# A change to a kernel

A Trainium2 kernel in raw Bass. Each change is traced through the code before it is run; then its result is given, and at the end why.

## The inputs

From the reference program:

~~~python
kernel_name = 'mk_gnn_ffn_d1_gnn_r8_59fa8b'
~~~

The reference program's inputs, by name, type and shape:

~~~text
x: float32 [6250, 256]
src: int32 [200000]
dst: int32 [200000]
L0_gnn_Wp: float32 [256, 256]
L0_gnn_a_src: float32 [1, 8, 32]
L0_gnn_a_trg: float32 [1, 8, 32]
L0_gnn_Wskip: float32 [256, 256]
L0_gnn_bias: float32 [256]
L0_ffn_Wr: float32 [256, 8]
L0_ffn_br: float32 [8]
L0_ffn_ln_g: float32 [8, 256]
L0_ffn_ln_b: float32 [8, 256]
L0_ffn_W1: float32 [8, 256, 1024]
L0_ffn_b1: float32 [8, 1024]
L0_ffn_W2: float32 [8, 1024, 256]
L0_ffn_b2: float32 [8, 256]
~~~

## The kernel

This version passes the check below. Parts that the changes do not touch are left out, as marked.

~~~python
from contextlib import ExitStack
import concourse.bass as bass
from concourse import mybir
F32 = mybir.dt.float32
F32R = mybir.dt.float32r
BF16 = mybir.dt.bfloat16
I32 = mybir.dt.int32
U32 = mybir.dt.uint32
ALU = mybir.AluOpType
ACT = mybir.ActivationFunctionType
X = mybir.AxisListType.X
P = 128
N, D = 6250, 256
E = 200000
H, FO = 8, 32
NX, HID = 8, 1024
# ... lines 17 to 19 left out
NP = 125
NT = N // NP
NODE_PARTS = (slice(0, 112), slice(112, NP))
KD = D // P
ROW = D + H
SUB = 128
SET = 4
G = 2 * SET
ROUND = 8
STEPS_A_ROUND = ROUND * SET // G
BUF = 4
Q = 4
EROW = Q * SUB
NSUB = -(-E // SUB)
STEPS = STEPS_A_ROUND * -(-NSUB // (STEPS_A_ROUND * G))
IT = STEPS // STEPS_A_ROUND
AHEAD = 3
EC = -(-E // (P * EROW))
# ... lines 38 to 44 stand in the diff
PASSES = -(-N // NP)
WHOLE = 1.5 * 2 ** 23
BY_TABLE = "the chip's own tables hold it, clamped to this range"
TOK = 256
HALF = TOK // P
JH = HID // P
CAP = -(-(N + TOK) // TOK) * TOK
FILL = TOK
XROW = D + 1
def tile(t, n=NP):
    return bass.ds(t * n, n)
def value_of(engine, count):
    return engine.snap(engine.to_reg(count))
def m_v(mv, t):
    return mv[:, bass.ds(t, 1), :].rearrange("p a k -> p (a k)")
# ... lines 60 to 65 stand in the diff
        def sb(name, shape, dt=F32):
            return ctx.enter_context(nc.sbuf_tensor(name, shape, dt))
        banks = ctx.enter_context(nc.psum_tensor("banks", [P, 8, 512], F32))
        bank = [banks[:, k, :] for k in range(8)]
        m = dict(
            banks=banks,
            iota=sb("iota", [P, P]), iota_p=sb("iota_p", [P, 1]), ident=sb("ident", [P, P]),
            lower=sb("lower", [P, P]), ones=sb("ones", [P, P]), zero16=sb("zero16", [P, ROW], BF16),
            begun=ctx.enter_context(nc.semaphore("begun")),
            cap_row=sb("cap_row", [P, NX]), ident_r=sb("ident_r", [P, P], F32R),
            acc=sb("acc", [NP, NT + 2, ROW]), neg_bound=sb("neg_bound", [P, 1]),
            ln_eps=sb("ln_eps", [P, 1]), eps=sb("eps", [P, 1]),
            gaps=sb("gaps", [NP, NT]), warm=[sb(f"warm{k}", [P, 1]) for k in range(3)], weights=sb("weights", [NP, NT, 2]),
            result_row=sb("result_row", [NP, NT, 2]), counts=sb("counts", [1, NX, 4], I32),
            br=sb("br", [NP, NX]), wr=sb("wr", [P, KD, NX]),
        )
        with ExitStack() as edge_ctx:
            def esb(name, shape, dt=F32):
                return edge_ctx.enter_context(nc.sbuf_tensor(name, shape, dt))
            m.update(src_tab=esb("src_tab", [P, COLS], I32), dst_tab=esb("dst_tab", [P, COLS]),
                     place_tab=esb("place_tab", [P, (STEPS + AHEAD) * G]), key_tab=esb("key_tab", [P, (STEPS + AHEAD) * G]),
# ... lines 87 to 96 stand in the diff
def find_keys(nc, m, step, settle):
    def by_step(t):
        return t[:, 0:(STEPS + AHEAD) * G].rearrange("p (s g) -> p s g", g=G)
    key, inside = m["key_tab"], m["inside_tab"]
    step(nc.vector.tensor_tensor(by_step(key), by_step(m["dst_tab"]),
                                 m["base_tab"][:].unsqueeze(2).to_broadcast([P, STEPS + AHEAD, G]), ALU.subtract))
# ... lines 103 to 109 left out
def edge_tables(nc, m, bank, src, dst):
    with ExitStack() as ctx:
        def sb(name, shape, dt=F32):
            return ctx.enter_context(nc.sbuf_tensor(name, shape, dt))
        def sem(name):
            return ctx.enter_context(nc.semaphore(name))
        raw = {"src": sb("src_raw", [P, EC, EROW], I32), "dst": sb("dst_raw", [P, EC, EROW], I32)}
        rows = {"src": sb("src_rows", [P, EC, EROW]), "dst": sb("dst_rows", [P, EC, EROW])}
        lowest, highest = sb("lowest", [P, EC]), sb("highest", [P, EC])
        ends = sb("ends", [P, 2, EC, P])
        top = sb("step_top", [P, STEPS])
# ... lines 121 to 124 left out
        pe_input, turned = sem("pe_input"), sem("turned")
# ... lines 126 to 128 left out
        iota, ident = m["iota"], m["ident"]
# ... lines 130 to 153 left out
        def _(dve):
# ... lines 155 to 178 left out
            last = rows["dst"][:, EC - 1, :]
# ... lines 180 to 210 left out
            step(nc.vector.tensor_copy(m["passes"][:], span_int[0:1, :]))
# ... lines 212 to 229 left out
        def _(pe):
            pe.wait_ge(consts, 5)
            for c in range(EC):
                for k, name in enumerate(("dst", "src")):
# ... lines 234 to 237 left out
                    for j in range(Q):
                        mm = nc.tensor.transpose(bank[2 * (c % 2) + k][:, j * P:(j + 1) * P],
                                                 rows[name][:, c, j * P:(j + 1) * P], ident[:])
                    mm.then_inc(turned, 1)
            for k in range(2):
                pe.wait_ge(pe_input, k + 3)
                for c in range(EC):
                    mm = nc.tensor.matmul(bank[4 + k][:, c * P:(c + 1) * P], ends[:, k, c, :], ident[:],
                                          start=True, stop=True)
                mm.then_inc(pe_step, 1)
        @block.scalar
        def _(act):
            for c in range(EC):
                act.wait_ge(turned, 2 * c + 2)
# ... lines 252 to 259 stand in the diff
        def sem(name):
# ... lines 261 to 289 stand in the diff
                sp.sem_clear(done)
            sp.dma_start(wp[:], Wp.rearrange("(c p) d -> p c d", p=P)).then_inc(w_loaded, 16)
            sp.dma_start(wskip[:], Wskip.rearrange("(c p) d -> p c d", p=P)).then_inc(w_loaded, 16)
# ... lines 293 to 364 stand in the diff
            nc.vector.tensor_tensor(parts[2], st_rest[:], parts[1], ALU.subtract)
            dve.wait_ge(max_pe, 1)
            nc.vector.tensor_reduce(bound[0:2, 0:1], bank[6][0:2, 0:NP], X, ALU.max).then_inc(max_step, 1)
            dve.wait_ge(max_pe, 2)
            nc.vector.tensor_copy(bound[:, 1:2], bank[7][:, 0:1]).then_inc(max_step, 1)
            dve.wait_ge(max_step, 3)
            nc.vector.tensor_scalar(top[:, 0:1], bound[:, 1:2], SLOPE, None, ALU.mult).then_inc(max_step, 1)
            dve.wait_ge(max_step, 4)
            nc.vector.tensor_tensor(top[:, 1:2], top[:, 0:1], bound[:, 1:2], ALU.max).then_inc(max_step, 1)
            dve.wait_ge(max_step, 5)
# ... lines 375 to 380 stand in the diff
                for c in range(KD):
                    nc.tensor.transpose(bank[3 * k][:, c * P:(c + 1) * P], wp[:, c, at], m["ident"][:])
                    nc.tensor.transpose(bank[3 * k + 1][:, c * P:(c + 1) * P], wskip[:, c, at], m["ident"][:])
                if k == 0:
                    pe.wait_ge(heads, 2 * H)
                for c in range(KD):
# ... lines 387 to 416 stand in the diff
            nc.tensor.matmul(bank[7][:, 0:1], m["ones"][0:2, :], bound[0:2, 0:1], start=True,
                             stop=True).then_inc(max_pe, 1)
        @block.scalar
        def _(act):
# ... lines 421 to 464 stand in the diff
        def sem(name):
            return ctx.enter_context(nc.semaphore(name))
        def sems(name, n=BUF):
# ... lines 468 to 474 stand in the diff
        target, raw_score, score = (tiles(s, [P, SET, H]) for s in ("target", "raw_score", "score"))
        weighed = sb("weighed", [P, BUF * SET, ROW])
# ... lines 477 to 487 stand in the diff
            "added", "scored", "factor_ready", "exp_ready", "weigh_done", "sum_done"))
        st_picked, st_ready, acc_added, max_masked, max_kept = (sems(s, 2) for s in (
# ... lines 490 to 495 stand in the diff
            _, (passes,) = nc.values_load_multi_w_load_instructions(
                m["passes"][0:1, 0:1], engines=[engine.engine], min_val=1, max_val=PASSES)
            with engine.Fori(0, passes) as w:
                with engine.Fori(0, IT) as it:
                    body(nc.s_assert_within(engine.snap(w * IT + it), 0, PASSES * IT,
                                            skip_runtime_bounds_check_because=BY_TABLE), it, w)
                if after:
                    after(w)
            return nc.s_assert_within(engine.snap(passes * IT), IT, PASSES * IT,
                                      skip_runtime_bounds_check_because=BY_TABLE)
        def counts(engine, c, n):
            values = [value_of(engine, 2 * c + q + 1) for q in range(n)]
            return lambda s: values[s // BUF]
        @block.gpsimd
# ... lines 510 to 528 stand in the diff
                for k in range(BUF):
                    pool.wait_ge(weigh_done[k], used)
                nc.gpsimd.inc_swdge_sem(gathered, [16 * SET * 2 * IT] * BUF, mode="sub")
                pool.sem_inc(forgotten, 1)
            over_passes(pool, body, forget_gathers)
        @block.tensor
        def _(pe):
            def turn(s, copied, compared):
                if copied is not None:
                    pe.wait_ge(turn_copied[(s - 2) % BUF], copied)
                pe.wait_ge(onehot_ready[s % BUF], compared)
                for i in range(SET):
                    mm = nc.tensor.matmul(turn_bank[s % 2][:, i * P:(i + 1) * P], onehot16[s % ROUND][:, i, :],
                                          ident16[:], start=True, stop=True)
                mm.then_inc(turned[s % BUF], 1)
            def target_scores(s, count, read):
                pe.wait_ge(turn_copied[s % BUF], count)
                pe.wait_ge(st_ready[s // 2 % 2], count)
                if read is not None:
                    pe.wait_ge(reduced[(s - 2) % BUF], read)
                for i in range(SET):
                    mm = nc.tensor.matmul(z[s % 2][:, i, :], onehot_t[s % BUF][:, i * P:(i + 1) * P],
                                          st_w[s // 2 % BUF][:], start=True, stop=True)
                mm.then_inc(z_ready[s % BUF], 1)
            def sums(u, now, weighed_count):
                k = u % BUF
                if u % 2 == 0:
                    pe.wait_ge(acc_added[u // 2 % 2], now)
                pe.wait_ge(exp_ready[k], now)
                pe.wait_ge(weigh_done[k], weighed_count)
                for i in range(SET):
                    mm = nc.tensor.matmul(acc_bank[u // 2 % 2][:, 0:ROW], onehot[u][:, i, :],
# ... lines 561 to 572 stand in the diff
                    pe.sem_inc(sum_done[k], 1)
            nc.tensor.matmul(acc_bank[1][:, 0:ROW], m["zero16"][:, 0:P], m["zero16"][:], start=True, stop=True
                             ).then_inc(sum_done[BUF - 1], 1)
            pe.wait_ge(peak_dve, 3)
            turn(0, None, 1)
# ... lines 578 to 583 left out
            nc.tensor.transpose(bank[4][0:1, 0:P], top[:], m["ident"][:]).then_inc(peak_pe, 1)
            pe.wait_ge(peak_dve, 5)
            nc.tensor.matmul(bank[5][:, 0:1], m["ones"][0:1, :], peak[:], start=True, stop=True).then_inc(peak_pe, 1)
        @block.vector
        def _(dve):
# ... lines 589 to 596 left out
            def pick(s, it, tile_of, count):
                q, b = s % 2, s % BUF
                col = STEPS_A_ROUND * it + 1 + s
                st = [m["st_parts"][:, bass.ds(t, 1), :].rearrange("p a k -> p (a k)") for t in (tile_of, tile_of + 1)]
                nc.vector.tensor_scalar(st_pick[q][:], st[1], m["nextt"][:, bass.ds(col, 1)], None, ALU.mult
                                        ).then_inc(st_picked[q], 1)
                dve.wait_ge(st_picked[q], count)
                nc.vector.scalar_tensor_tensor(st_w[b][:], st[0], m["upper"][:, bass.ds(col, 1)], st_pick[q][:],
                                               ALU.mult, ALU.add).then_inc(st_ready[q], 1)
            def reduce(s, count):
                dve.wait_ge(z_ready[s % BUF], count)
                nc.vector.tensor_reduce(target[s % BUF][:], z_parts[s % 2], X, ALU.add).then_inc(reduced[s % BUF], 1)
            def add(u, now, landed):
                k = u % BUF
                dve.wait_ge(reduced[k], now)
                dve.wait_ge(gathered[k], landed)
                nc.vector.tensor_tensor(raw_score[k][:], rows[k][:, :, D:ROW], target[k][:], ALU.add
                                        ).then_inc(added[k], 1)
                dve.wait_ge(added[k], now)
# ... lines 616 to 648 left out
            def body(c, it, w):
                at = counts(dve, c, 4)
                landed = [value_of(dve, 16 * SET * (2 * it + q + 1)) for q in range(2)]
                tile_of = tiles_of_steps(STEPS_A_ROUND * it, 7)
                for u in range(ROUND):
                    add(u, at(u), landed[u // BUF])
                    reduce(u + 1, at(u + 5))
                    if u % 2:
                        accumulate((u - 3) // 2 % 2, STEPS_A_ROUND * it + (u - 1) // 2, tile_of[(u - 1) // 2],
                                   at(u + 2), at(u - 1))
                    else:
                        pick(u // 2 + 2, it, tile_of[u // 2 + 3], at(u + 4))
                    compare(u + 5, it, at(u + 1))
                    weigh(u, at(u))
                    if u % 2:
                        largest(u, it, at(u), at(u + 1))
# ... lines 665 to 685 left out
            nc.vector.tensor_copy(ident16[:], m["ident"][:]).then_inc(peak_dve, 1)
# ... lines 687 to 696 left out
            count = over_passes(dve, body, next_windows)
            (last,) = tiles_of_steps(0, 1)
            accumulate(1, 0, last, value_of(dve, 2 * count + 1), value_of(dve, 2 * count + 1))
            nc.vector.tensor_reduce(top[:], runmax[:].rearrange("p k h -> p (k h)"), X, ALU.max).then_inc(peak_dve, 1)
            dve.wait_ge(peak_pe, 1)
            nc.vector.tensor_reduce(peak[:], bank[4][0:1, 0:P], X, ALU.max).then_inc(peak_dve, 1)
            dve.wait_ge(peak_pe, 2)
# ... lines 704 to 709 stand in the diff
                nc.scalar.copy(onehot_t[s % BUF][:], turn_bank[s % 2][:]).then_inc(turn_copied[s % BUF], 1)
            def exponentials(u, now):
                k = u % BUF
                act.wait_ge(scored[k], now)
                nc.scalar.activation(factor[u % 2], score[k][:], ACT.Exp, bias=m["neg_bound"][:]
                                     ).then_inc(factor_ready[k], 1)
# ... lines 716 to 727 stand in the diff
        @block.sync
# ... lines 729 to 734 stand in the diff
            return ctx.enter_context(nc.sbuf_tensor(name, shape, dt))
        def sem(name):
            return ctx.enter_context(nc.semaphore(name))
        def sems(name, n=2):
            return [sem(f"{name}{k}") for k in range(n)]
        C = 5
        CHUNKS = NT // C
        xin, skin = ([sb(f"{s}{b}", [NP, C, D]) for b in range(2)] for s in ("r_xin", "r_skin"))
        den = sb("den", [NP, NT, H])
        att, positive, ex = sb("att", [NP, C, D]), sb("positive", [NP, C, D]), sb("ex", [NP, C, D])
        stats, mv = sb("r_stats", [NP, C, 6]), sb("r_mv", [NP, NT, 2])
        std1, rstd1, var2, std2, rstd12 = (sb(s, [NP, NT]) for s in ("std1", "rstd1", "var2", "std2", "rstd12"))
        xl, xlt = sb("xl", [NP, C, D]), sb("xlt", [P, C * KD, NP])
        xn = [sb(f"r_xn{b}", [NP, C, 2, XROW]) for b in range(2)]
# ... lines 749 to 761 left out
        consts, skin_used, x_used, ex_ready, r_ready, aggregated, std1_ready, var2_ready, std2_ready = (sem(s) for s in (
            "r_consts", "skin_used", "x_used", "ex_ready", "r_ready", "aggregated", "std1_ready", "var2_ready", "std2_ready"))
        xl_ready, xlt_psum, xlt_ready, logit_psum, mask_ready, ranked, slot_ready, xn_first, xn_ready = (sem(s) for s in (
            "xl_ready", "xlt_psum", "xlt_ready", "logit_psum", "mask_ready", "ranked", "slot_ready", "xn_first", "r_xn_ready"))
        dve_step, end_step, weight_exp = sem("route_step"), sem("end_step"), sem("weight_exp")
        counted, count_ready, filled = sem("counted"), sem("count_ready"), sem("filled")
# ... lines 768 to 789 left out
        def _(dve):
# ... lines 791 to 894 left out
            nc.vector.tensor_copy(ones16[:], m["ones"][0:NP, 0:NP]).then_inc(consts, 1)
# ... lines 896 to 916 left out
            last = [0]
# ... lines 918 to 939 left out
        def _(act):
# ... lines 941 to 945 left out
            def deviations(c):
                act.wait_ge(aggregated, C * (c + 1))
                nc.scalar.activation(std1[:, of(c)], mv[:, of(c), 1], ACT.Sqrt, bias=m["ln_eps"][0:NP, :]
                                     ).then_inc(std1_ready, 1)
                act.wait_ge(var2_ready, c + 1)
                nc.scalar.activation(std2[:, of(c)], var2[:, of(c)], ACT.Sqrt, bias=m["ln_eps"][0:NP, :]
                                     ).then_inc(std2_ready, 1)
            def copy_turned(c):
                act.wait_ge(xlt_psum, c + 1)
                nc.scalar.copy(xlt[:], turn_bank[:, :, 0:NP]).then_inc(xlt_ready, 1)
# ... lines 956 to 971 left out
        def _(pe):
            def logits_of(c):
                for u in range(C):
                    pe.wait_ge(xl_ready, C * c + u + 1)
                    for k in range(KD):
                        mm = nc.tensor.transpose(turn_bank[:, u * KD + k, 0:NP], xl[:, u, k * P:(k + 1) * P],
# ... lines 978 to 980 left out
                for u in range(C):
                    for k in range(KD):
                        mm = nc.tensor.matmul(logit_bank[:, u * NX:(u + 1) * NX], xlt[:, u * KD + k, :], m["wr"][:, k, :],
                                              start=(k == 0), stop=(k == KD - 1))
                mm.then_inc(logit_psum, 1)
            def ranks_of(c):
# ... lines 987 to 990 left out
                for v in range(C):
                    mm = nc.tensor.matmul(rank_bank[:, v:C, :], ones16[:],
# ... lines 993 to 1015 left out
def expert_phase(nc, m, bank, xg, y2, ln_g, ln_b, W1, b1, W2, b2):
    with ExitStack() as ctx:
        def sb(name, shape, dt=F32):
            return ctx.enter_context(nc.sbuf_tensor(name, shape, dt))
        def sem(name):
            return ctx.enter_context(nc.semaphore(name))
        def sems(name, n=2):
            return [sem(f"{name}{k}") for k in range(n)]
# ... lines 1024 to 1029 left out
        xt, xth, xtl = sb("f_xt", [P, KD, TOK]), sb("f_xth", [P, KD, TOK], F32R), sb("f_xtl", [P, KD, TOK], F32R)
# ... lines 1031 to 1036 left out
        HB = len(h_bank)
# ... lines 1038 to 1152 left out
            def normalize(g, s):
                for h in range(HALF):
                    dve.wait_ge(row_used[h], g + 1)
                    nc.vector.tensor_copy(goes_next[:, h:h + 1], xrow[:, h, D:XROW])
                    for k in range(KD):
                        nc.vector.tensor_scalar(xt[:, k, h * P:(h + 1) * P], x_bank[h][:, k * P:(k + 1) * P],
                                                params[:, s, GAIN + k:GAIN + k + 1], params[:, s, SHIFT + k:SHIFT + k + 1],
                                                ALU.mult, ALU.add).then_inc(xt_step, 1)
                dve.wait_ge(xt_step, XT_STEPS * g + XT_STEPS - 2)
                nc.vector.tensor_copy(xth[:], xt[:]).then_inc(xt_step, 1)
                dve.wait_ge(xt_step, XT_STEPS * g + XT_STEPS - 1)
                nc.vector.tensor_tensor(xtl[:], xt[:], xth[:].bitcast(F32), ALU.subtract).then_inc(xt_step, 1)
# ... lines 1165 to 1196 left out
            def load(e):
                def one(w):
                    return w[bass.ds(e, 1)]
                if not isinstance(e, int) or e > 0:
                    pool.wait_ge(w_low, 3 * e)
                    pool.wait_ge(w_high, 2 * e)
                with nc.allow_non_contiguous_dma(reason="small rows of parameters, once an expert"):
                    for to, of in (
                        (w1_raw[:], one(W1).rearrange("o (k p) h -> p (o k) h", p=P)),
                        (w2_raw[:], one(W2).rearrange("o (j p) d -> p (o j) d", p=P)),
                        (params_raw[:, GAIN:GAIN + KD], one(ln_g).rearrange("o (k p) -> p (o k)", p=P)),
                        (params_raw[:, SHIFT:SHIFT + KD], one(ln_b).rearrange("o (k p) -> p (o k)", p=P)),
                        (params_raw[:, B1:B1 + JH], one(b1).rearrange("o (j p) -> p (o j)", p=P)),
                        (params_raw[:, B2:B2 + D], one(b2).to_broadcast([P, D])),
                    ):
                        pool.dma_start(to, of).then_inc(raw_loaded, 16)
# ... lines 1213 to 1236 left out
def combine_phase(nc, m, y2, out):
    with ExitStack() as ctx:
        def sb(name, shape, dt=F32):
            return ctx.enter_context(nc.sbuf_tensor(name, shape, dt))
        def sems(name, n=2):
            return [ctx.enter_context(nc.semaphore(f"{name}{k}")) for k in range(n)]
# ... lines 1243 to 1301 left out
~~~

## The check

Each version is built for the chip and then run in the instruction-level simulator with its race detector on. The run must end, and the outputs must be finite and agree with the reference within bounds. A version can fail by a data race, a semaphore race, a deadlock, NaN or inf, wrong values, a read of memory that it has not written, or a refusal by the build. The simulator fills memory that was never written with NaN and refuses most reads of bytes that still belong to an earlier tile.

## Change 1, to the kernel above

~~~diff
--- before.py
+++ after.py
@@ -38,7 +38,7 @@
 EFULL = E // EROW
 ETAIL = E - EFULL * EROW
 COLS = EC * P * Q
-assert (STEPS + AHEAD) * G <= COLS
+assert STEPS * G + ROUND * SET <= COLS
 NO_NODE = 16384
 PARTS = 3
 ZC = PARTS * H
@@ -60,6 +60,7 @@
 def gnn_ffn(nc, x, src, dst, Wp, a_src, a_trg, Wskip, bias, Wr, br, ln_g, ln_b, W1, b1, W2, b2, out):
     table = nc.dram_tensor("proj_table", (N, ROW), F32).ap()
     skip_rows = nc.dram_tensor("skip_rows", (N, D), F32).ap()
+    xt_rows = nc.dram_tensor("xt_rows", (NT, P, KD * NP), F32).ap()
     xg = nc.dram_tensor("tokens_by_expert", (NX * CAP, XROW), F32).ap()
     y2 = nc.dram_tensor("results_by_token", (2 * N + P, D), F32).ap()
     with ExitStack() as ctx:
@@ -87,10 +88,11 @@
                      inside_tab=esb("inside_tab", [P, (STEPS + AHEAD) * G]),
                      base_tab=esb("base_tab", [P, STEPS + AHEAD]), tile_int=esb("tile_int", [1, 1 + STEPS + AHEAD], I32),
                      upper=esb("upper", [P, 1 + STEPS + AHEAD]), nextt=esb("nextt", [P, 1 + STEPS + AHEAD]),
-                     passes=esb("passes", [1, 1], I32), st_parts=esb("st_parts", [P, NT + 2, ZC], BF16))
+                     passes=esb("passes", [1, 1], I32), st_parts=esb("st_parts", [P, NT + 2, ZC], BF16),
+                     w_skip=esb("w_skip", [P, KD, D]), bias_row=esb("bias_row", [1, D]))
             edge_tables(nc, m, bank, src, dst)
-            node_phase(nc, m, bank, x, Wp, a_src, a_trg, Wskip, bias, Wr, br, table, skip_rows)
-            edge_phase(nc, m, bank, table)
+            node_phase(nc, m, bank, x, Wp, a_src, a_trg, Wskip, bias, Wr, br, table, xt_rows, skip_rows)
+            edge_phase(nc, m, bank, table, xt_rows, skip_rows)
         route_phase(nc, m, bank, x, skip_rows, xg)
         expert_phase(nc, m, bank, xg, y2, ln_g, ln_b, W1, b1, W2, b2)
         combine_phase(nc, m, y2, out)
@@ -252,8 +254,8 @@
                 nc.scalar.copy(m["src_tab"][:, c * P * Q:(c + 1) * P * Q].rearrange("p (r j) -> p j r", j=Q),
                                bank[2 * (c % 2) + 1][:].rearrange("p (j r) -> p j r", j=Q)).then_inc(src_out, 1)
             act.wait_ge(src_out, EC)
-            nc.scalar.copy(m["src_tab"][:, STEPS * G:(STEPS + AHEAD) * G], m["src_tab"][:, 0:AHEAD * G])
-def node_phase(nc, m, bank, x, Wp, a_src, a_trg, Wskip, bias, Wr, br, table, skip_rows):
+            nc.scalar.copy(m["src_tab"][:, STEPS * G:STEPS * G + ROUND * SET], m["src_tab"][:, 0:ROUND * SET])
+def node_phase(nc, m, bank, x, Wp, a_src, a_trg, Wskip, bias, Wr, br, table, xt_rows, skip_rows):
     with ExitStack() as ctx:
         def sb(name, shape, dt=F32):
             return ctx.enter_context(nc.sbuf_tensor(name, shape, dt))
@@ -261,29 +263,38 @@
             return ctx.enter_context(nc.semaphore(name))
         def sems(name, n=2):
             return [sem(f"{name}{k}") for k in range(n)]
+        PAIRS, XB = NT // 2, 3
         wp, wskip = sb("wp", [P, KD, D]), sb("wskip", [P, KD, D])
         a_cols = sb("a_cols", [P, 2, KD])
         a_heads = sb("a_heads", [P, KD, 2 * H])
-        bias_b = sb("bias_b", [NP, D])
-        w_table, w_skip = sb("w_table", [P, KD, ROW]), sb("w_skip", [P, KD, ROW])
-        xin, xn, xt = sb("xin", [NP, 2, D]), sb("xn", [NP, 2, D]), sb("xt", [P, 2, KD, NP])
-        stats, mv = sb("stats", [NP, 2, 6]), sb("mv", [NP, 2, 2])
-        std, rstd = sb("std", [NP, 2]), sb("rstd", [NP, 2])
-        trow, srow = sb("trow", [NP, 2, ROW]), sb("srow", [NP, 2, D])
-        st_all, st_rest = sb("st_all", [NP, NT, H]), sb("st_rest", [NP, NT, H])
-        maxima, top, bound = sb("maxima", [NP, 2, H]), sb("top", [P, 2]), sb("bound", [P, 2])
+        w_table, w_skip = sb("w_table", [P, KD, ROW + H]), m["w_skip"]
+        xin = [sb(f"xin{b}", [NP, 2, D]) for b in range(XB)]
+        xn = [sb(f"xn{b}", [NP, 2, D]) for b in range(2)]
+        xt = [sb(f"xt{b}", [P, 2, KD, NP]) for b in range(XB)]
+        stats, mv = sb("stats", [NP, 2, 2, 6]), sb("mv", [NP, 2, 2, 2])
+        std, rstd = sb("std", [NP, 2, 2]), sb("rstd", [NP, 2, 2])
+        trow, srow = [sb(f"trow{b}", [NP, 2, ROW]) for b in range(2)], sb("srow", [NP, D])
+        scores, st_rest = sb("scores", [NP, 2, NT, H]), sb("st_rest", [NP, NT, H])
+        top, bound = sb("top", [P, 2]), sb("bound", [P, 2])
         begun, st_step = m["begun"], sem("st_step")
         w_loaded, heads_zero, heads = sem("w_loaded"), sem("heads_zero"), sem("heads")
         w_turned, w_ready, max_step, max_pe = sem("w_turned"), sem("w_ready"), sem("max_step"), sem("max_pe")
-        x_loaded, norm_step, std_done, xn_ready = (sems(s) for s in ("x_loaded", "norm_step", "std_done", "xn_ready"))
-        xt_psum, xt_ready, projected, trow_ready, srow_ready, dve_out = (sems(s) for s in (
-            "xt_psum", "xt_ready", "projected", "trow_ready", "srow_ready", "dve_out"))
-        trow_stored, srow_stored = sems("trow_stored"), sems("srow_stored")
-        m["spent_by_nodes"] = [*x_loaded, *norm_step, *std_done, *trow_stored, *srow_stored, *xn_ready, *xt_psum, *xt_ready,
-                               *projected, *trow_ready, *srow_ready, *dve_out, w_loaded, heads_zero, heads, w_turned,
-                               w_ready, max_step, max_pe, st_step]
+        x_loaded, xt_stored, trow_stored = sems("x_loaded", XB), sems("xt_stored", XB), sems("trow_stored")
+        counted, aggregated, std_done, inverted, xn_ready, xt_psum, xt_ready, projected, trow_ready, scored = (
+            sem(s) for s in ("counted", "aggregated", "std_done", "inverted", "xn_ready", "xt_psum", "xt_ready",
+                             "projected", "trow_ready", "n_scored"))
+        srow_psum, srow_ready, srow_stored = sem("srow_psum"), sem("srow_ready"), sem("srow_stored")
+        m["spent_by_nodes"] = [w_loaded, heads_zero, heads, w_turned, w_ready, max_step, max_pe, st_step, *x_loaded,
+                               *xt_stored, *trow_stored, counted, aggregated, std_done, inverted, xn_ready, xt_psum,
+                               xt_ready, projected, trow_ready, scored, srow_psum, srow_ready, srow_stored]
         block = ctx.enter_context(nc.Block())
         LOADS = 7
+        def turned(i):
+            return bank[i % 2].rearrange("p (c n) -> p c n", n=P)
+        def projection(t):
+            return bank[2 + t % 4][0:NP, 0:ROW + H]
+        def pair(rows, i):
+            return rows[i * 2 * NP:(i + 1) * 2 * NP, :].rearrange("(u p) d -> p u d", u=2)
         @block.sync
         def _(sp):
             for done in m["spent"]:
@@ -293,72 +304,94 @@
             with nc.allow_non_contiguous_dma(reason="256 words, once"):
                 for k, a in enumerate((a_src, a_trg)):
                     sp.dma_start(a_cols[:, k, :], a.rearrange("o (c q) f -> (q f) (o c)", c=KD)).then_inc(w_loaded, 16)
-            sp.dma_start(bias_b[:], bias.rearrange("(o d) -> o d", o=1).to_broadcast([NP, D])).then_inc(w_loaded, 16)
+            sp.dma_start(m["bias_row"][:], bias.rearrange("(o d) -> o d", o=1)).then_inc(w_loaded, 16)
             sp.dma_start(m["wr"][:], Wr.rearrange("(k p) e -> p k e", p=P)).then_inc(w_loaded, 16)
             sp.dma_start(m["br"][:], br.rearrange("(o e) -> o e", o=1).to_broadcast([NP, NX])).then_inc(w_loaded, 16)
-            with sp.Fori(0, NT // 2) as i:
-                for u in range(2):
-                    sp.wait_ge(xn_ready[u], i)
-                    sp.dma_start(xin[:, u, :], x[tile(2 * i + u), :]).then_inc(x_loaded[u], 16)
+            def load(i):
+                if i >= XB:
+                    sp.wait_ge(xn_ready, 2 * (i - XB + 1))
+                sp.dma_start(xin[i % XB][:], pair(x, i)).then_inc(x_loaded[i % XB], 16)
+            def store_table(i):
+                sp.wait_ge(trow_ready, 2 * (i + 1))
+                sp.dma_start(pair(table, i), trow[i % 2][:]).then_inc(trow_stored[i % 2], 16)
+            for i in range(XB):
+                load(i)
+            for i in range(PAIRS):
+                sp.wait_ge(xt_ready, i + 1)
+                sp.dma_start(xt_rows[2 * i:2 * i + 2].rearrange("t p n -> p t n"),
+                             xt[i % XB][:].rearrange("p t k n -> p t (k n)")).then_inc(xt_stored[i % XB], 16)
+                if i:
+                    store_table(i - 1)
+                if i + XB < PAIRS:
+                    load(i + XB)
+            store_table(PAIRS - 1)
+            sp.wait_ge(srow_ready, 1)
+            sp.dma_start(skip_rows[(NT - 1) * NP:N, :], srow[:]).then_inc(srow_stored, 16)
+            sp.wait_ge(srow_stored, 16)
+            for b in range(2):
+                sp.wait_ge(trow_stored[b], 16 * len(range(b, PAIRS, 2)))
+            for b in range(XB):
+                sp.wait_ge(xt_stored[b], 16 * len(range(b, PAIRS, XB)))
         @block.vector
         def _(dve):
             nc.vector.memset(m["st_parts"][:], 0.0)
             nc.vector.memset(a_heads[:], 0.0).then_inc(heads_zero, 1)
-            nc.vector.memset(maxima[:], -3e38).then_inc(heads_zero, 1)
+            dve.wait_ge(heads_zero, 1)
+            def statistics(i):
+                b = i % 2
+                dve.wait_ge(x_loaded[i % XB], 16 * (i // XB + 1))
+                if i >= 2:
+                    dve.wait_ge(inverted, i - 1)
+                for u in range(2):
+                    nc.vector.bn_stats(stats[:, b, u, :], xin[i % XB][:, u, :]).then_inc(counted, 1)
+                for u in range(2):
+                    dve.wait_ge(counted, 2 * i + u + 1)
+                    nc.vector.bn_aggr(mv[:, b, u, :], stats[:, b, u, :]).then_inc(aggregated, 1)
+            def norms(i):
+                b = i % 2
+                dve.wait_ge(std_done, i + 1)
+                nc.vector.reciprocal(rstd[:, b, :], std[:, b, :]).then_inc(inverted, 1)
+                dve.wait_ge(inverted, i + 1)
+                if i >= 2:
+                    dve.wait_ge(xt_psum, i - 1)
+                for u in range(2):
+                    nc.vector.tensor_scalar(xn[b][:, u, :], xin[i % XB][:, u, :], mv[:, b, u, 0:1], rstd[:, b, u:u + 1],
+                                            ALU.subtract, ALU.mult).then_inc(xn_ready, 1)
+            def keep_scores(i):
+                for t in (2 * i, 2 * i + 1):
+                    dve.wait_ge(projected, t + 1)
+                    nc.vector.tensor_copy(scores[:, :, t, :], projection(t)[:, D:D + 2 * H].rearrange(
+                        "p (s h) -> p s h", s=2)).then_inc(scored, 1)
+            statistics(0)
+            statistics(1)
             dve.wait_ge(w_loaded, 16 * LOADS)
-            dve.wait_ge(heads_zero, 2)
             for k in range(2):
                 for c in range(KD):
                     for q in range(P // FO):
                         at = slice(q * FO, (q + 1) * FO)
                         h = k * H + c * (P // FO) + q
                         nc.vector.tensor_copy(a_heads[at, c, h:h + 1], a_cols[at, k, c:c + 1]).then_inc(heads, 1)
+            norms(0)
+            norms(1)
             for k in range(KD):
                 dve.wait_ge(w_turned, k + 1)
-                for w, b, s in ((w_table, 3 * k, 0), (w_skip, 3 * k + 1, H)):
-                    nc.vector.tensor_copy(w[:, k, 0:D], bank[b][:, 0:D]).then_inc(w_ready, 1)
-                    nc.vector.tensor_copy(w[:, k, D:ROW], bank[3 * k + 2][:, s:s + H]).then_inc(w_ready, 1)
-            def normalize(i):
-                for u in range(2):
-                    dve.wait_ge(x_loaded[u], 16 * (i + 1))
-                    nc.vector.bn_stats(stats[:, u, :], xin[:, u, :]).then_inc(norm_step[u], 1)
-                    after = value_of(dve, 3 * i + 1)
-                    dve.wait_ge(begun, 1)
-                    dve.wait_ge(norm_step[u], after)
-                    nc.vector.bn_aggr(mv[:, u, :], stats[:, u, :]).then_inc(norm_step[u], 1)
-                    dve.wait_ge(std_done[u], i + 1)
-                    nc.vector.reciprocal(rstd[:, u:u + 1], std[:, u:u + 1]).then_inc(norm_step[u], 1)
-                    dve.wait_ge(norm_step[u], 3 * i + 3)
-                    dve.wait_ge(xt_psum[u], i)
-                    nc.vector.tensor_scalar(xn[:, u, :], xin[:, u, :], mv[:, u, 0:1], rstd[:, u:u + 1],
-                                            ALU.subtract, ALU.mult).then_inc(xn_ready[u], 1)
-            def results(i):
-                for u in range(2):
-                    t = 2 * i + u
-                    ps = bank[4 + u]
-                    dve.wait_ge(projected[u], i + 1)
-                    dve.wait_ge(srow_stored[u], 16 * i)
-                    dve.wait_ge(trow_stored[u], 16 * i)
-                    nc.vector.tensor_tensor(srow[:, u, :], ps[0:NP, 0:D], bias_b[:], ALU.add
-                                            ).then_inc(srow_ready[u], 1)
-                    nc.vector.tensor_copy(st_all[:, bass.ds(t, 1), :].rearrange("p a h -> p (a h)"), ps[0:NP, D:ROW])
-                    dve.wait_ge(dve_out[1 - u], 2 * i + 2 * u)
-                    dve.wait_ge(trow_ready[u], i + 1)
-                    nc.vector.tensor_tensor(maxima[:, 0, :], maxima[:, 0, :], trow[:, u, D:ROW], ALU.max
-                                            ).then_inc(dve_out[u], 1)
-                    nc.vector.tensor_tensor(maxima[:, 1, :], maxima[:, 1, :], ps[0:NP, D:ROW], ALU.max
-                                            ).then_inc(dve_out[u], 1)
-            normalize(0)
-            with dve.Fori(0, NT // 2 - 1) as i:
-                normalize(i + 1)
-                results(i)
-            results(NT // 2 - 1)
-            dve.wait_ge(dve_out[1], NT)
-            nc.vector.tensor_reduce(top[0:NP, :], maxima[:], X, ALU.max).then_inc(max_step, 1)
+                nc.vector.tensor_copy(w_table[:, k, 0:D], bank[3 * k][:, 0:D]).then_inc(w_ready, 1)
+                nc.vector.tensor_copy(w_table[:, k, D:D + 2 * H], bank[3 * k + 2][:, 0:2 * H]).then_inc(w_ready, 1)
+                nc.vector.tensor_copy(w_skip[:, k, :], bank[3 * k + 1][:, 0:D]).then_inc(w_ready, 1)
+            for i in range(PAIRS):
+                if i + 2 < PAIRS:
+                    statistics(i + 2)
+                keep_scores(i)
+                if i + 2 < PAIRS:
+                    norms(i + 2)
+            dve.wait_ge(scored, NT)
+            nc.vector.tensor_reduce(top[0:NP, :], scores[:].rearrange("p s t h -> p s (t h)"), X, ALU.max
+                                    ).then_inc(max_step, 1)
+            st_all = scores[:, 1]
             parts = [m["st_parts"][0:NP, 0:NT, q * H:(q + 1) * H] for q in range(PARTS)]
-            nc.vector.tensor_copy(parts[0], st_all[:]).then_inc(st_step, 1)
+            nc.vector.tensor_copy(parts[0], st_all).then_inc(st_step, 1)
             dve.wait_ge(st_step, 1)
-            nc.vector.tensor_tensor(st_rest[:], st_all[:], parts[0], ALU.subtract).then_inc(st_step, 1)
+            nc.vector.tensor_tensor(st_rest[:], st_all, parts[0], ALU.subtract).then_inc(st_step, 1)
             dve.wait_ge(st_step, 2)
             nc.vector.tensor_copy(parts[1], st_rest[:]).then_inc(st_step, 1)
             dve.wait_ge(st_step, 3)
@@ -375,6 +408,24 @@
             nc.vector.tensor_scalar(m["neg_bound"][:], top[:, 1:2], -1.0, None, ALU.mult)
         @block.tensor
         def _(pe):
+            def turn(i):
+                for u in range(2):
+                    pe.wait_ge(xn_ready, 2 * i + u + 1)
+                    for k in range(KD):
+                        mm = nc.tensor.transpose(turned(i)[:, u * KD + k, 0:NP], xn[i % 2][:, u, k * P:(k + 1) * P],
+                                                 m["ident"][0:NP, 0:NP])
+                mm.then_inc(xt_psum, 1)
+            def project(i):
+                pe.wait_ge(xt_ready, i + 1)
+                for u in range(2):
+                    t = 2 * i + u
+                    if t >= 4:
+                        pe.wait_ge(trow_ready, t - 3)
+                        pe.wait_ge(scored, t - 3)
+                    for k in range(KD):
+                        mm = nc.tensor.matmul(projection(t), xt[i % XB][:, u, k, :], w_table[:, k, :],
+                                              start=(k == 0), stop=(k == KD - 1))
+                    mm.then_inc(projected, 1)
             pe.wait_ge(w_loaded, 16 * LOADS)
             for k in range(KD):
                 at = slice(k * P, (k + 1) * P)
@@ -387,30 +438,16 @@
                     mm = nc.tensor.matmul(bank[3 * k + 2][:, 0:2 * H], wp[:, c, at], a_heads[:, c, :],
                                           start=(c == 0), stop=(c == KD - 1))
                 mm.then_inc(w_turned, 1)
-            pe.wait_ge(w_ready, 4 * KD)
-            def turn(i):
-                for u in range(2):
-                    pe.wait_ge(xn_ready[u], i + 1)
-                    pe.wait_ge(xt_ready[u], i)
-                    for k in range(KD):
-                        mm = nc.tensor.transpose(bank[u][:, k * P:k * P + NP], xn[:, u, k * P:(k + 1) * P],
-                                                 m["ident"][0:NP, 0:NP])
-                    mm.then_inc(xt_psum[u], 1)
-            def project(i):
-                for u in range(2):
-                    pe.wait_ge(xt_ready[u], i + 1)
-                    pe.wait_ge(trow_ready[u], i)
-                    pe.wait_ge(dve_out[u], 2 * i)
-                    for w, b in ((w_table, 2 + u), (w_skip, 4 + u)):
-                        for k in range(KD):
-                            mm = nc.tensor.matmul(bank[b][0:NP, 0:ROW], xt[:, u, k, :], w[:, k, :],
-                                                  start=(k == 0), stop=(k == KD - 1))
-                    mm.then_inc(projected[u], 1)
+            pe.wait_ge(w_ready, 3 * KD)
             turn(0)
-            with pe.Fori(0, NT // 2 - 1) as i:
+            for i in range(PAIRS):
+                if i + 1 < PAIRS:
+                    turn(i + 1)
                 project(i)
-                turn(i + 1)
-            project(NT // 2 - 1)
+            last = bank[1][0:NP, 0:D]
+            for k in range(KD):
+                nc.tensor.matmul(last, xt[(PAIRS - 1) % XB][:, 1, k, :], w_skip[:, k, :], start=(k == 0), stop=False)
+            nc.tensor.matmul(last, m["ones"][0:1, 0:NP], m["bias_row"][:], start=False, stop=True).then_inc(srow_psum, 1)
             pe.wait_ge(max_step, 1)
             nc.tensor.transpose(bank[6][0:2, 0:NP], top[0:NP, :], m["ident"][0:NP, 0:NP]).then_inc(max_pe, 1)
             pe.wait_ge(max_step, 2)
@@ -421,44 +458,35 @@
             act.wait_ge(begun, 1)
             nc.scalar.activation(m["warm"][1][:], m["ln_eps"][:], ACT.Sqrt)
             def deviations(i):
+                act.wait_ge(aggregated, 2 * (i + 1))
+                nc.scalar.activation(std[:, i % 2, :], mv[:, i % 2, :, 1], ACT.Sqrt, bias=m["ln_eps"][0:NP, :]
+                                     ).then_inc(std_done, 1)
+            def copy_turned(i):
+                act.wait_ge(xt_psum, i + 1)
+                if i >= XB:
+                    act.wait_ge(xt_stored[i % XB], 16 * (i // XB))
+                    act.wait_ge(projected, 2 * (i - XB + 1))
+                nc.scalar.copy(xt[i % XB][:].rearrange("p t k n -> p (t k) n"), turned(i)[:, :, 0:NP]
+                               ).then_inc(xt_ready, 1)
+            def keep_rows(i):
                 for u in range(2):
-                    act.wait_ge(norm_step[u], 3 * i + 2)
-                    nc.scalar.activation(std[:, u:u + 1], mv[:, u, 1:2], ACT.Sqrt, bias=m["ln_eps"][0:NP, :]
-                                         ).then_inc(std_done[u], 1)
-            def copy_turned(i, u):
-                act.wait_ge(xt_psum[u], i + 1)
-                act.wait_ge(projected[u], i)
-                nc.scalar.copy(xt[:, u, :, :], bank[u][:, 0:KD * P].rearrange("p (k n) -> p k n", k=KD)[:, :, 0:NP]
-                               ).then_inc(xt_ready[u], 1)
-            def results(i, u):
-                t = 2 * i + u
-                act.wait_ge(projected[u], i + 1)
-                act.wait_ge(trow_stored[u], 16 * i)
-                act.wait_ge(dve_out[u], 2 * i)
-                nc.scalar.copy(trow[:, u, 0:ROW], bank[2 + u][0:NP, 0:ROW]).then_inc(trow_ready[u], 1)
-            def store(i, u):
-                t = 2 * i + u
-                act.wait_ge(trow_ready[u], i + 1)
-                act.wait_ge(srow_ready[u], i + 1)
-                act.dma_start(table[tile(t), :], trow[:, u, :]).then_inc(trow_stored[u], 16)
-                act.dma_start(skip_rows[tile(t), :], srow[:, u, :]).then_inc(srow_stored[u], 16)
+                    t = 2 * i + u
+                    act.wait_ge(projected, t + 1)
+                    if u == 0 and i >= 2:
+                        act.wait_ge(trow_stored[i % 2], 16 * (i // 2))
+                    nc.scalar.copy(trow[i % 2][:, u, :], projection(t)[:, 0:ROW]).then_inc(trow_ready, 1)
             deviations(0)
-            for u in range(2):
-                copy_turned(0, u)
-            with act.Fori(0, NT // 2 - 1) as i:
-                deviations(i + 1)
-                for u in range(2):
-                    copy_turned(i + 1, u)
-                    results(i, u)
-                for u in range(2):
-                    store(i, u)
-            for u in range(2):
-                results(NT // 2 - 1, u)
-                store(NT // 2 - 1, u)
-            for u in range(2):
-                act.wait_ge(trow_stored[u], 16 * (NT // 2))
-                act.wait_ge(srow_stored[u], 16 * (NT // 2))
-def edge_phase(nc, m, bank, table):
+            deviations(1)
+            copy_turned(0)
+            for i in range(PAIRS):
+                if i + 2 < PAIRS:
+                    deviations(i + 2)
+                if i + 1 < PAIRS:
+                    copy_turned(i + 1)
+                keep_rows(i)
+            act.wait_ge(srow_psum, 1)
+            nc.scalar.copy(srow[:], bank[1][0:NP, 0:D]).then_inc(srow_ready, 1)
+def edge_phase(nc, m, bank, table, xt_rows, skip_rows):
     with ExitStack() as ctx:
         def sb(name, shape, dt=F32):
             return ctx.enter_context(nc.sbuf_tensor(name, shape, dt))
@@ -468,7 +496,7 @@
             return [sem(f"{name}{k}") for k in range(n)]
         def tiles(name, shape, dt=F32, n=BUF):
             return [sb(f"{name}{k}", shape, dt) for k in range(n)]
-        idx, rows = tiles("idx", [P, SET], I32), tiles("rows", [P, SET, ROW])
+        idx, rows = tiles("idx", [P, BUF * SET], I32, n=2), tiles("rows", [P, SET, ROW])
         onehot, onehot_t = tiles("onehot", [P, SET, P], n=ROUND), tiles("onehot_t", [P, SET * P], BF16)
         onehot16 = [o[:].bitcast(BF16).rearrange("p s (e half) -> p s e half", half=2)[:, :, :, 1] for o in onehot]
         ident16 = sb("ident16", [P, P], BF16)
@@ -477,11 +505,13 @@
         masked, runmax = (sb(name, [P, G, H]) for name in ("masked", "runmax"))
         st_pick, st_w = tiles("st_pick", [P, ZC], BF16, n=2), tiles("st_w", [P, ZC], BF16)
         top, peak = sb("edge_top", [P, 1]), sb("peak", [1, 1])
+        xt, srow = sb("e_xt", [P, KD, NP]), sb("e_srow", [NP, D])
         acc_bank, turn_bank = bank[0:2], bank[2:4]
         z = [b[:, 0:SET * ZC].rearrange("p (s h) -> p s h", s=SET) for b in bank[4:6]]
         z_parts = [b[:, 0:SET * ZC].rearrange("p (s q h) -> p s h q", s=SET, q=PARTS) for b in bank[4:6]]
         factor = [b[:, 0:SET * H].rearrange("p (s h) -> p s h", s=SET) for b in bank[6:8]]
         node_row = [b[:, P:2 * P] for b in bank[6:8]]
+        skip_bank = bank[6][0:NP, D:2 * D]
         idx_ready, gathered, onehot_ready, turned, turn_copied, z_ready, reduced = (sems(s) for s in (
             "idx_ready", "gathered", "onehot_ready", "turned", "turn_copied", "z_ready", "reduced"))
         added, scored, factor_ready, exp_ready, weigh_done, sum_done = (sems(s) for s in (
@@ -490,6 +520,8 @@
             "st_picked", "st_ready", "acc_added", "max_masked", "max_kept"))
         peak_dve, peak_pe, windows_moved, forgotten = (sem(s) for s in (
             "peak_dve", "peak_pe", "windows_moved", "forgotten"))
+        xt_landed, xt_loaded, skip_psum, srow_ready, srow_landed = (sem(s) for s in (
+            "e_xt_landed", "e_xt_loaded", "skip_psum", "e_srow_ready", "e_srow_landed"))
         begun = m["begun"]
         block = ctx.enter_context(nc.Block())
         def over_passes(engine, body, after=None):
@@ -510,19 +542,18 @@
         def _(pool):
             def body(c, it, w):
                 at = counts(pool, c, 2)
+                one_more = value_of(pool, c + 1)
                 for u in range(ROUND):
-                    k = u % BUF
+                    k, half = u % BUF, u // BUF
                     pool.wait_ge(begun, 1)
-                    pool.wait_ge(weigh_done[k], at(u))
-                    nc.gpsimd.tensor_copy(idx[k][:], m["src_tab"][:, bass.ds(ROUND * SET * it + u * SET, SET)]
-                                          ).then_inc(idx_ready[k], 1)
-                    pool.wait_ge(begun, 1)
-                    pool.wait_ge(idx_ready[k], at(u))
+                    if k == 0:
+                        pool.wait_ge(idx_ready[half], one_more)
                     pool.wait_ge(weigh_done[k], at(u))
                     for i in range(SET):
+                        col = k * SET + i
                         nc.gpsimd.indirect_dma_start(
                             rows[k][:, i, :], None, table,
-                            bass.IndirectOffsetOnAxis(ap=idx[k][:, i:i + 1], axis=0)).then_inc(gathered[k], 16)
+                            bass.IndirectOffsetOnAxis(ap=idx[half][:, col:col + 1], axis=0)).then_inc(gathered[k], 16)
             def forget_gathers(w):
                 used = value_of(pool, 2 * IT * (w + 1) + 1)
                 pool.wait_ge(begun, 1)
@@ -561,12 +592,20 @@
                                           weighed[:, k * SET + i, :], start=(u % 2 == 0 and i == 0),
                                           stop=(u % 2 == 1 and i == SET - 1), skip_group_check=True)
                 mm.then_inc(sum_done[k], 1)
+            def skip_row(now):
+                pe.wait_ge(xt_loaded, now)
+                for k in range(KD):
+                    nc.tensor.matmul(skip_bank, xt[:, k, :], m["w_skip"][:, k, :], start=(k == 0), stop=False)
+                nc.tensor.matmul(skip_bank, m["ones"][0:1, 0:NP], m["bias_row"][:], start=False, stop=True
+                                 ).then_inc(skip_psum, 1)
             def body(c, it, w):
                 at = counts(pe, c, 3)
                 for u in range(ROUND):
                     turn(u + 4, at(u + 2), at(u + 4))
                     target_scores(u + 2, at(u + 2), at(u))
                     sums(u, at(u), at(u + 4))
+                    if u == 3:
+                        skip_row(value_of(pe, c + 1))
             for k in range(BUF):
                 pe.sem_inc(z_ready[k], 1)
                 if k < BUF - 1:
@@ -704,6 +743,9 @@
             nc.vector.tensor_scalar(m["eps"][:], bank[5][:, 0:1], DEN_EPS, None, ALU.mult)
         @block.scalar
         def _(act):
+            def sources(half, it):
+                col = ROUND * SET * it + half * BUF * SET
+                nc.scalar.copy(idx[half][:], m["src_tab"][:, bass.ds(col, BUF * SET)]).then_inc(idx_ready[half], 1)
             def copy_turned(s, count):
                 act.wait_ge(z_ready[s % BUF], count)
                 act.wait_ge(turned[s % BUF], count)
@@ -716,12 +758,21 @@
                 act.wait_ge(sum_done[k], now)
                 nc.scalar.activation(weighed[:, k * SET:(k + 1) * SET, D:ROW], score[k][:], ACT.Exp,
                                      bias=m["neg_bound"][:]).then_inc(exp_ready[k], 1)
+            def copy_skip(now):
+                act.wait_ge(skip_psum, now)
+                nc.scalar.copy(srow[:], skip_bank).then_inc(srow_ready, 1)
             def body(c, it, w):
                 at = counts(act, c, 3)
                 for u in range(ROUND):
+                    if u == 5:
+                        copy_skip(value_of(act, c + 1))
                     exponentials(u, at(u))
+                    if u % BUF == BUF - 1:
+                        sources(u // BUF, it + 1)
                     copy_turned(u + 3, at(u + 3))
             nc.scalar.activation(m["warm"][0][:], m["neg_bound"][:], ACT.Exp)
+            for half in range(2):
+                sources(half, 0)
             for s in range(3):
                 copy_turned(s, 1)
             over_passes(act, body)
@@ -729,6 +780,19 @@
         def _(sp):
             for done in m["spent_by_nodes"]:
                 sp.sem_clear(done)
+            def body(c, it, w):
+                sp.dma_start(xt[:], xt_rows[bass.ds(it, 1)].rearrange("t p (k n) -> p (t k) n", k=KD)
+                             ).then_inc(xt_landed, 16)
+                sp.wait_ge(xt_landed, 16)
+                sp.sem_clear(xt_landed)
+                sp.sem_inc(xt_loaded, 1)
+                after = value_of(sp, c + 1)
+                sp.wait_ge(begun, 1)
+                sp.wait_ge(srow_ready, after)
+                sp.dma_start(skip_rows[tile(it), :], srow[:]).then_inc(srow_landed, 16)
+                sp.wait_ge(srow_landed, 16)
+                sp.sem_clear(srow_landed)
+            over_passes(sp, body)
 def route_phase(nc, m, bank, x, skip_rows, xg):
     with ExitStack() as ctx:
         def sb(name, shape, dt=F32):
~~~

### Trace

1. The diff, hunk by hunk.
 - The assert now bounds `STEPS * G + ROUND * SET`.
 - A new DRAM tensor `xt_rows` appears. `w_skip` moves into `edge_ctx`, and `bias_row` is new there. The phase calls get new arguments.
 - `edge_tables`: the tail copy of `src_tab` grows from `AHEAD*G` to `ROUND*SET` columns.
 - `node_phase`: loops are unrolled over PAIRS, with `xin`/`xt` 3 deep and `xn`/`trow` 2 deep. `turned(i)` is bank i%2 and `projection(t)` is bank 2+t%4. Semaphores are new, stores move from ACT to SP, and only the last skip tile is made here.
 - `edge_phase`: `idx` becomes two tiles filled by ACT, PE gains `skip_row` into `skip_bank` in bank 6, ACT gains `copy_skip`, and SP gains a loop that loads `xt` and stores `srow`.

2. Constants. NT = 50, PAIRS = 25. NSUB = 1563, STEPS_A_ROUND = 4, STEPS = 196, IT = 49, EC = 4, COLS = 2048. The assert gives 1568 + 32 = 1600, which holds. The edge loop makes skip tiles 0..48 and the node phase makes tile 49, so all 50 are covered.

3. Do the sources stay valid? ACT issues `sources(half, 0)` twice, so each `idx_ready[half]` is 1, and Pool at c = 0 waits for 1. In trip c, after `exponentials(3)`, ACT rewrites idx[0] for it+1. `scored` for steps 0..3 follows `gathered[k]`, so all 16 gathers that read idx[0] have landed. At it = 48 the columns are 1568..1599, the copied tail, which also serves it = 0 of a later pass. Closed.

4. Node inputs. `load(3)` waits `xn_ready` ≥ 2, meaning pair 0 is consumed. `load(24)` waits for 44, meaning pair 21. `bn_stats` of that slot precedes its normalisation on DVE. `w_loaded` still gets seven loads, 112. `copy_turned(3)` waits `xt_stored[0]` ≥ 16 and `projected` ≥ 2, so pair 0 is stored and projected. `keep_rows(2)` waits `trow_stored[0]` ≥ 16. These close.

5. Node weights and PE. `w_ready` gets 3 per k, total 6 = 3*KD, so banks 0..5 are evacuated before `turn(0)`. `turn(2)` reuses bank 0 after `project(0)` waited `xt_ready` ≥ 1. `project` at t = 4 waits `trow_ready` and `scored` ≥ 1, so both readers left bank 2. The final skip matmul uses bank 1, whose last occupant, pair 23, was copied before `project(23)`. `bias_row` is one of the seven loads, and `xt[24 % 3]` holds pair 24. Closed.

6. Node cycles: SP at i waits `xt_ready` i+1, then `trow_ready` 2i, then `xn_ready` 2(i+1). DVE makes `norms(i+2)` after `keep_scores(i)`. PE runs `turn(i+1)` before `project(i)`. Trip 0 has norms 0 and 1 in advance, a middle trip is one pair behind, and the last trip skips the look-ahead. No cycle is found. The end waits are 16*13 and 16*12 for trow, 16*9, 16*8 and 16*8 for xt. These match.

7. Are two engines now on one projection bank? DVE: `dve.wait_ge(projected, t + 1)` then reads `projection(t)[:, D:D + 2 * H]`. ACT: `act.wait_ge(projected, t + 1)` then reads `projection(t)[:, 0:ROW]`. Both start from the same increment, on bank 2+t%4, partitions 0..124, and nothing orders them. Before the change DVE read bank 4+u and ACT bank 2+u, and the src maximum came from `trow` in SBUF. The Trainium skill's PSUM page says ScalarE and VectorE reads of one bank and quadrant collide, reads against reads included. Open as a bank conflict; whether the detector counts two reads is not shown.

8. Edge SP loop. `xt_landed` is waited at 16 and cleared by the same queue before the next DMA. `xt` is rewritten only after `srow_ready` c+1, which follows `copy_skip` and hence the matmuls. `srow` is rewritten only after the next `xt_loaded`, which follows `srow_landed`. PE waits `xt_loaded` c+1, ACT waits `skip_psum` c+1, SP waits `srow_ready` c+1: a chain without a cycle. `w_skip` and `bias_row` live in `edge_ctx`, written in the node phase. Closed.

9. Who else uses bank 6? `factor[0]` is bank 6 columns 0..31, `node_row[0]` columns 128..255, and `skip_bank` columns 256..511. The bytes are disjoint, but the bank and the quadrants are shared. `skip_row` starts after `sums(3)`, which waited `exp_ready[3]` and `weigh_done[3]` at at(7), so weighing of step 3 is over and factors 0..3 are spent.

10. What can run beside it? After `weigh(3)` DVE goes on to `add(4)`, which needs `reduced[0]` and `gathered[0]`, neither tied to `skip_row`. ACT runs `exponentials(4)`: `act.wait_ge(scored[k], now)`, then `nc.scalar.activation(factor[u % 2], ...)` with u = 4, so factor[0], bank 6. The next wait, `sum_done[0]` for step 0, comes after that write and does not involve `skip_psum`. `copy_skip` stands at u == 5, after `exponentials(4)`. So ACT's write and PE's five matmuls into bank 6 have no order either way. The start of `skip_row` also depends on `xt_loaded`, a DMA round trip, so it may slide later.

11. The inverse direction gives no cover: PE waits on nothing of step 4 before `skip_row`. `factor_ready` for step 4 also lets DVE read bank 6 in its weighing, beside the matmuls or beside ACT's `copy_skip`. DVE's weighing lines are left out, though `factor` is its evident operand. The PSUM page reports a TensorE write against a ScalarE write at disjoint columns of one bank as a collision; semaphores must guard by bank and quadrant. This repeats in every one of the 49 trips.

12. Space: the edge phase gains about 2 KiB for `e_xt` and `e_srow` and 3 KiB for `w_skip` and `bias_row`; the growth is small. Operands are legal: one-bank fp32 matmuls of 256 columns, a K = 1 bias row, and ACT reading PSUM.

13. Weighing. Counters, slots and values close throughout. Two PSUM sharings remain: DVE and ACT reading one projection bank in the node phase, met first if two reads count, and the unordered PE and ACT writes into bank 6 in the edge phase. Both are bank conflicts. The forecast is a reported race on PSUM; the remaining doubt is whether the detector judges by bank or by bytes.

Verdict before the run: it fails with a data race (chance of passing: 36 in 100).

### Result

The version failed with a data race.

~~~text
PsumBankConflict: PSUM bank conflict (core 0): Activation READ(banks) and the earlier DVE READ(banks) both use PSUM bank 2, partitions 0-31, and nothing orders them: the earlier instruction is DVE instruction #93 and engine Activation is only synchronized with DVE instructions through #92.
Prior Instruction I-462 : DVE TensorCopy wait:S[projected]>=1 out=[dt.float32@scores_set:[[800, 125], [400, 2], [1, 8]]] in=[dt.float32@banks_set+1280:[[4096, 125], [1, 16]]]  update:S[n_scored]++1
Current Instruction I-1300 : ACT TensorCopy wait:S[projected]>=1 out=[dt.float32@trow0_set:[[528, 125], [1, 264]]] in=[dt.float32@banks_set+1024:[[4096, 125], [1, 264]]]  update:S[trow_ready]++1
~~~

## Trying a fix

Step 7 found it: DVE I-462 (`n_scored`) and Activation I-1300 (`trow_ready`) both read bank 2 on `projected` >= 1. `keep_scores` must wait for `trow_ready`, which ACT never derives from `scored`. Steps 10-11's bank 6 slip also needs a home shared only by PE and ACT: `turn_bank`.

~~~diff
--- before.py
+++ after.py
@@ -361,4 +361,5 @@
                 for t in (2 * i, 2 * i + 1):
                     dve.wait_ge(projected, t + 1)
+                    dve.wait_ge(trow_ready, t + 1)
                     nc.vector.tensor_copy(scores[:, :, t, :], projection(t)[:, D:D + 2 * H].rearrange(
                         "p (s h) -> p s h", s=2)).then_inc(scored, 1)
@@ -512,5 +513,5 @@
         factor = [b[:, 0:SET * H].rearrange("p (s h) -> p s h", s=SET) for b in bank[6:8]]
         node_row = [b[:, P:2 * P] for b in bank[6:8]]
-        skip_bank = bank[6][0:NP, D:2 * D]
+        skip_bank = turn_bank[0][0:NP, 0:D]
         idx_ready, gathered, onehot_ready, turned, turn_copied, z_ready, reduced = (sems(s) for s in (
             "idx_ready", "gathered", "onehot_ready", "turned", "turn_copied", "z_ready", "reduced"))
@@ -593,5 +594,6 @@
                                           stop=(u % 2 == 1 and i == SET - 1), skip_group_check=True)
                 mm.then_inc(sum_done[k], 1)
-            def skip_row(now):
+            def skip_row(now, copied):
+                pe.wait_ge(turn_copied[2], copied)
                 pe.wait_ge(xt_loaded, now)
                 for k in range(KD):
@@ -599,12 +601,13 @@
                 nc.tensor.matmul(skip_bank, m["ones"][0:1, 0:NP], m["bias_row"][:], start=False, stop=True
                                  ).then_inc(skip_psum, 1)
+                pe.wait_ge(srow_ready, now)
             def body(c, it, w):
                 at = counts(pe, c, 3)
                 for u in range(ROUND):
+                    if u == 4:
+                        skip_row(value_of(pe, c + 1), at(u + 2))
                     turn(u + 4, at(u + 2), at(u + 4))
                     target_scores(u + 2, at(u + 2), at(u))
                     sums(u, at(u), at(u + 4))
-                    if u == 3:
-                        skip_row(value_of(pe, c + 1))
             for k in range(BUF):
                 pe.sem_inc(z_ready[k], 1)
~~~

`trow_ready` puts ACT's read before DVE's. In the edge loop the skip row takes bank 2 after turn 6 is copied, and turn 8 waits for `srow_ready`. ACT reaches `copy_skip` after `copy_turned(7)`, which needs only turns PE has already issued, so no cycle appears. The risk is a deadlock or another hidden conflict in left-out lines; the printed counts close, so a pass is likelier. Chance of passing: 77 in 100.

The patched version passed the check.

The run confirms that the patched version builds and passes; it was not run on a chip. The patch cures the reported fault; no run tested its bank 6 hunks alone. DVE and ACT lose their overlapping reads, and PE holds turn 8 for the skip copy. `keep_rows` could wait for `scored` instead, so "must wait" is too strong. The forecast's "never derives from `scored`" holds only for the same tile: from t = 4 on `projected`, and so `trow_ready`, follows `scored` at t - 3, which is an earlier tile and makes no cycle. The forecast's "needs only turns" is false: `act.wait_ge(z_ready[s % BUF], count)` also waits for `target_scores(3)`, which PE issues earlier.

## Why change 1 failed

Before the change separate banks protected these results: ACT read `bank[2 + u]` and DVE `bank[4 + u]`.

The deciding rule comes from the Trainium skill's PSUM page: any two engines that access one bank and quadrant at the same time collide, reads against reads included. On a chip, where the two reads meet in time, the run completes with status 1004 and the colliding reads can return wrong data, so the kernel could go wrong there too.

The trace in hindsight. The forecast before the run was right, and step 7 decided it. Step 10 is false in "PE's five matmuls": KD = 2, so `skip_row` issues 2 + 1 = 3. Step 7's doubt whether two reads count is settled: the detector reports them. The two reads share columns 256 to 263 of the bank, so this run does not show whether reads of disjoint columns would be reported, and step 13's doubt about bank or bytes stays open. The second suspected fault, ACT `factor` writes against `skip_row` in bank 6, was reported by no run: the first fault stopped the failing version, and the patched version moves `skip_bank` into `turn_bank[0]`, written after turn 6 is copied and read by ACT before turn 8. Step 11 is false in "PE waits on nothing of step 4 before `skip_row`": `target_scores(4)`, issued at u = 2, waits for `turn_copied[0]` of step 4. What PE does not wait for is that step's `factor` write and its weighing, so the missing order in bank 6 stands. Step 11 leaned on the left-out weighing lines for DVE's read.

To carry over. When a change merges two matmul outputs into one PSUM bank, check whether two engines can access it with nothing to order them, as where both wait only for the same semaphore increment; accesses of two engines to one bank and quadrant need an order between them, even where both only read.
